# A change to a kernel

A Trainium2 kernel in Tile for eight cores. Each change is traced through the code before it is run; then its result is given, and at the end why.

## The inputs

From the reference program:

~~~python
kernel_name = 'mk_macaron_d1_jaxref_r8_2306fb'
~~~

The reference program's inputs, by name, type and shape, before any split over the cores:

~~~text
L0_attn_x: bfloat16 [1, 1024, 256]
L0_attn_w_qkv: bfloat16 [256, 768]
L0_attn_w_g: bfloat16 [256, 256]
L0_attn_w_proj: bfloat16 [256, 256]
L0_attn_gn_weight: bfloat16 [256]
L0_attn_gn_bias: bfloat16 [256]
L0_ffn_gate_w: bfloat16 [256, 768]
L0_ffn_up_w: bfloat16 [256, 768]
L0_ffn_down_w: bfloat16 [768, 256]
L0_ffn_gate_scale: bfloat16 [768]
L0_ffn_up_scale: bfloat16 [768]
L0_ffn_down_scale: bfloat16 [256]
~~~

## The kernel

This version passes the check below.

~~~python
import ml_dtypes
import numpy as np
import concourse.bass as bass
import concourse.tile as tile
from concourse import mybir
from concourse.libnrt import PhysicalAddress, get_dma_mask_from_physical, logical_to_physical_core_id
F32 = mybir.dt.float32
BF16 = mybir.dt.bfloat16
FP16 = mybir.dt.float16
I16 = mybir.dt.int16
ACTF = mybir.ActivationFunctionType
ALU = mybir.AluOpType
AX = mybir.AxisListType
ENG = mybir.EngineType
EPS = 1e-5
GROUPS = [list(range(8))]
SENDERS = [(1, 2), (3, 4, 5), (6, 7)]
def input_shard_spec():
    return {"L0_attn_x": (None, ("core_a", "core_b", "hbm"), None)}
def _core_tables():
    C, H, D, T = 256, 16, 16, 1024
    d = np.arange(C)
    j = d // 2
    dim_scale = (2.0 * j + 0.4 * C) / (1.4 * C)
    inv_freq = 1.0 / 10000.0 ** (2.0 * j / C)
    pos = np.arange(T, dtype=np.float64)[:, None]
    scale = dim_scale[None, :] ** (pos / 512.0)
    ang = inv_freq[None, :] * pos
    gamma = 1.0 - 2.0 ** (-5.0 - (d // D))
    dec = gamma[None, :] ** pos
    sgn = np.where(d % 2 == 0, -1.0, 1.0)[None, :]
    cos, sin = np.cos(ang) * scale, np.sin(ang) * scale * sgn
    qf, kf = dec * D ** -0.5, 1.0 / dec
    tab = np.concatenate([cos * kf, sin * kf, cos * qf, sin * qf], axis=1)
    earlier = np.zeros((8, 128, 7, 128))
    for r in range(8):
        for c in range(r):
            earlier[r, :, c] = np.eye(128)
    return tab.astype(ml_dtypes.bfloat16), earlier.reshape(8 * 128, 7 * 128).astype(ml_dtypes.bfloat16)
def _consts():
    p = np.arange(128)
    causal = (p[:, None] % 64 <= np.arange(64)[None, :]).astype(np.float64)
    same = (p[:, None] // 16 == p[None, :] // 16).astype(np.float64)
    pair = (p[:, None] // 32 == p[None, :] // 32).astype(np.float64)
    blk32 = ((p[:, None] % 32) // 16 == np.arange(32)[None, :] // 16).astype(np.float64)
    rest = np.concatenate([same, same / 16.0, pair, causal, blk32], axis=1)
    return np.eye(128).astype(ml_dtypes.bfloat16), rest.astype(ml_dtypes.bfloat16)
def kernel(tc, ins, outs):
    nc = tc.nc
    pid = nc.sync.partition_id()
    tab_np, earlier_np = _core_tables()
    id_np, rest_np = _consts()
    dram = dict(
        tab=nc.inline_tensor(tab_np, name="xpos_tab"),
        earlier=nc.inline_tensor(earlier_np, name="earlier_chunks"),
        ident=nc.inline_tensor(id_np, name="ident_mat"),
        rest=nc.inline_tensor(rest_np, name="const_mats"),
    )
    with (
        tc.sbuf_pool(name="sb", bufs=1) as sb,
        tc.psum_pool(name="ps", bufs=7) as ps,
        tc.psum_pool(name="pw", bufs=1) as pw,
        tc.manual_schedule(engines={ENG.PE, ENG.Activation, ENG.DVE, ENG.Pool, ENG.SP}),
    ):
        _body(tc, nc, ins, outs, pid, dram, sb, ps, pw)
def _body(tc, nc, ins, outs, pid, dram, sb, ps, pw):
    V, A, G, P, S = nc.vector, nc.scalar, nc.gpsimd, nc.tensor, nc.sync
    out = outs[0]
    x = ins["L0_attn_x"]
    def bank(shape, dt=F32, name="bank"):
        return ps.tile(shape, dt, tag="b", name=name)
    def t(shape, dt, name):
        return sb.tile(shape, dt, name=name)
    x_sb = t([128, 256], BF16, "x_sb")
    S.dma_start(out=x_sb[:], in_=x[0])
    ident = t([128, 128], BF16, "ident")
    A.dma_start(out=ident[:], in_=dram["ident"][:, :])
    wg_r = t([128, 2, 768], BF16, "wg_r")
    wu_r = t([128, 2, 768], BF16, "wu_r")
    wd_r = t([128, 6, 256], BF16, "wd_r")
    gview = ins["L0_ffn_gate_w"][:, :].rearrange("(k p) i -> p k i", p=128)
    uview = ins["L0_ffn_up_w"][:, :].rearrange("(k p) i -> p k i", p=128)
    dview = ins["L0_ffn_down_w"][:, :].rearrange("(k p) o -> p k o", p=128)
    for h in range(2):
        s = slice(h * 384, (h + 1) * 384)
        S.dma_start(out=wg_r[:, :, s], in_=gview[:, :, s])
        S.dma_start(out=wu_r[:, :, s], in_=uview[:, :, s])
    for h in range(2):
        S.dma_start(out=wd_r[:, 3 * h:3 * h + 3, :], in_=dview[:, 3 * h:3 * h + 3, :])
    wqkv = t([128, 2, 768], BF16, "wqkv")
    qview = ins["L0_attn_w_qkv"][:, :].rearrange("(k p) i -> p k i", p=128)
    S.dma_start(out=wqkv[:, :, 512:768], in_=qview[:, :, 512:768])
    S.dma_start(out=wqkv[:, :, 0:512], in_=qview[:, :, 0:512])
    wpr = t([128, 2, 256], BF16, "wpr")
    S.dma_start(out=wpr[:], in_=ins["L0_attn_w_proj"][:, :].rearrange("(k p) i -> p k i", p=128))
    gnv = t([4, 128], BF16, "gnv")
    S.dma_start(out=gnv[0:2, :], in_=ins["L0_attn_gn_weight"][:].rearrange("(a b) -> a b", b=128))
    S.dma_start(out=gnv[2:4, :], in_=ins["L0_attn_gn_bias"][:].rearrange("(a b) -> a b", b=128))
    tab = t([128, 4, 256], BF16, "tab")
    S.dma_start(out=tab[:], in_=dram["tab"][bass.ds(pid * 128, 128), :].rearrange("p (a c) -> p a c", a=4))
    cst = t([128, 480], BF16, "cst")
    S.dma_start(out=cst[:], in_=dram["rest"][:, :])
    same16, blk16, pair = (cst[:, 128 * i:128 * i + 128] for i in range(3))
    causal, blk32 = cst[:, 384:448], cst[:, 448:480]
    wgt = t([128, 2, 256], BF16, "wgt")
    S.dma_start(out=wgt[:], in_=ins["L0_attn_w_g"][:, :].rearrange("(k p) i -> p k i", p=128))
    gs_b = t([128, 768], BF16, "gs_b")
    S.dma_start(out=gs_b[:], in_=ins["L0_ffn_gate_scale"][:].unsqueeze(0).broadcast_to([128, 768]))
    ds_b = t([128, 256], BF16, "ds_b")
    S.dma_start(out=ds_b[:], in_=ins["L0_ffn_down_scale"][:].unsqueeze(0).broadcast_to([128, 256]))
    mci = t([128, 7, 128], BF16, "mci")
    S.dma_start(out=mci[:], in_=dram["earlier"][bass.ds(pid * 128, 128), :].rearrange("p (c t) -> p c t", c=7))
    epst = t([128, 1], F32, "epst")
    V.memset(epst[:], EPS)
    eps2 = t([128, 1], F32, "eps2")
    V.memset(eps2[:], EPS * EPS)
    warm = t([128, 512], BF16, "warm")
    V.memset(warm[:], 0.0)
    A.preload_act_table_set("abs_reciprocal_sqrt_and_small")
    vec = t([14, 128], BF16, "vec")
    G.dma_start(out=vec[0:6, :], in_=ins["L0_ffn_gate_scale"][:].rearrange("(a b) -> a b", b=128))
    G.dma_start(out=vec[6:12, :], in_=ins["L0_ffn_up_scale"][:].rearrange("(a b) -> a b", b=128))
    G.dma_start(out=vec[12:14, :], in_=ins["L0_ffn_down_scale"][:].rearrange("(a b) -> a b", b=128))
    mhalf = t([128, 1], F32, "mhalf")
    G.memset(mhalf[:], -0.5)
    meanm = t([128, 128], BF16, "meanm")
    G.memset(meanm[:], 1.0 / 256)
    ones = t([128, 128], BF16, "ones")
    G.memset(ones[:], 1.0)
    v_eo = t([128, 544], BF16, "v_eo")
    G.memset(v_eo[:], 0.0)
    q_eo = t([128, 544], BF16, "q_eo")
    G.memset(q_eo[:], 0.0)
    allx = []
    for h, ranks in enumerate(SENDERS):
        a = t([128, len(ranks), 256], BF16, f"allx{h}")
        G.memset(a[:], 0.0)
        allx.append(a)
    wps = pw.tile([128, 512], F32, name="wps")
    def keep_warm(n, cols=512):
        for _ in range(n):
            P.matmul(wps[:, 0:cols], lhsT=warm[:, 0:128], rhs=warm[:, 0:cols], start=True, stop=True)
    def eo(tile_):
        v = tile_[:].rearrange("p (e x) -> p e x", e=2)[:, :, 0:256]
        return v.rearrange("p e (i z) -> p e i z", z=32)[:, :, :, 0:16]
    def by_parity(ap):
        return ap.rearrange("p (i e d) -> p e i d", e=2, d=16)
    Q0 = 2.0 ** -8 * (1 + 2.0 ** -13)
    BIG = 1.5 * 2.0 ** 30
    wg_q = t([128, 2, 768], FP16, "wg_q")
    wu_q = t([128, 2, 768], FP16, "wu_q")
    wd_q = t([128, 6, 256], FP16, "wd_q")
    def q1(dst, src, eng):
        if eng is A:
            A.mul(dst, src, Q0)
        elif eng is G:
            G.tensor_scalar(dst, src, Q0, 1.0, ALU.mult, ALU.mult)
        else:
            V.tensor_scalar(dst, src, Q0, None, ALU.mult)
    def q2(dst):
        hi = dst.bitcast(I16)
        V.tensor_scalar(hi, hi, BIG, BIG, ALU.add, ALU.subtract)
    h0, h1 = slice(0, 384), slice(384, 768)
    keep_warm(7)
    st1 = t([128, 6], F32, "st1")
    V.bn_stats(st1[:], x_sb[:])
    mv1 = t([128, 2], F32, "mv1")
    V.bn_aggr(mv1[:], st1[:])
    rs1 = t([128, 1], F32, "rs1")
    A.activation(rs1[:], mv1[:, 1:2], ACTF.Abs_reciprocal_sqrt, bias=epst[:])
    A.preload_act_table_set("silu_and_others")
    xc1 = t([128, 256], BF16, "xc1")
    V.tensor_scalar(xc1[:], x_sb[:], mv1[:, 0:1], None, ALU.subtract)
    xn1 = t([128, 256], BF16, "xn1")
    V.tensor_scalar(xn1[:], xc1[:], rs1[:], None, ALU.mult)
    q1(wg_q[:, :, h0], wg_r[:, :, h0], V)
    q2(wg_q[:, :, h0])
    q1(wu_q[:, :, h0], wu_r[:, :, h0], V)
    def transposes(src, name):
        tp = bank([128, 2, 128], BF16, name)
        for m in range(2):
            P.transpose(tp[:, m, :], src[:, m * 128:(m + 1) * 128], ident[:])
        return tp
    xnp = transposes(xn1, "xnp")
    xcp = transposes(xc1, "xcp")
    xT1 = t([128, 2, 128], BF16, "xT1")
    A.copy(xT1[:], xnp[:])
    xcT = t([128, 2, 128], BF16, "xcT")
    A.copy(xcT[:], xcp[:])
    vps = bank([128, 14], BF16, "vps")
    P.transpose(vps[:], vec[:], ident[:14, :14])
    def gate_up(i, xT, nm):
        c = slice(i * 128, (i + 1) * 128)
        pg = bank([128, 128], name=f"{nm}pg{i}")
        for k in range(2):
            P.matmul(pg[:], lhsT=wg_q[:, k, c], rhs=xT[:, k, :], start=k == 0, stop=k == 1)
        pu = bank([128, 128], name=f"{nm}pu{i}")
        for k in range(2):
            P.matmul(pu[:], lhsT=wu_q[:, k, c], rhs=xT[:, k, :], start=k == 0, stop=k == 1)
        return pg, pu
    def act_gate(i, pg, sg):
        A.activation(sg[:, i, :], pg[:], ACTF.Silu, scale=vecs[:, i:i + 1])
    def fuse(i, pu, sg, fT):
        V.scalar_tensor_tensor(fT[:, i, :], pu[:], vecs[:, 6 + i:7 + i], sg[:, i, :], op0=ALU.mult, op1=ALU.mult)
    fT1 = t([128, 6, 128], BF16, "fT1")
    sg1 = t([128, 6, 128], BF16, "sg1")
    acc1 = bank([128, 2, 128], name="acc1")
    def down_T(i):
        for m in range(2):
            P.matmul(
                acc1[:, m, :], lhsT=wd_q[:, i, m * 128:(m + 1) * 128], rhs=fT1[:, i, :],
                start=i == 0 and m == 0, stop=i == 5 and m == 1,
            )
    d0, d1 = wd_q[:, 0:3, :], wd_q[:, 3:6, :]
    q2(wu_q[:, :, h0])
    q1(wg_q[:, :, h1], wg_r[:, :, h1], V)
    vecs = t([128, 14], F32, "vecs")
    V.tensor_scalar(vecs[:, 0:12], vps[:, 0:12], 256.0, None, ALU.mult)
    V.tensor_scalar(vecs[:, 12:14], vps[:, 12:14], 128.0, None, ALU.mult)
    q2(wg_q[:, :, h1])
    q1(wu_q[:, :, h1], wu_r[:, :, h1], V)
    q1(d0, wd_r[:, 0:3, :], G)
    q1(d1, wd_r[:, 3:6, :], G)
    for i in range(6):
        pg, pu = gate_up(i, xT1, "f1")
        act_gate(i, pg, sg1)
        fuse(i, pu, sg1, fT1)
        if i == 0:
            q2(wu_q[:, :, h1])
        if i == 2:
            q2(d0)
        if i == 4:
            q2(d1)
    for i in range(6):
        down_T(i)
    gps = bank([128, 4], BF16, "gps")
    P.transpose(gps[:], gnv[:], ident[:4, :4])
    keep_warm(1)
    gns = t([128, 4], F32, "gns")
    A.copy(gns[:], gps[:])
    vw = wqkv[:, :, 512:768].rearrange("p k (h d) -> p k h d", d=16)
    vsum = t([128, 2, 16], F32, "vsum")
    V.tensor_reduce(vsum[:], vw, axis=AX.X, op=ALU.add)
    vmean = t([128, 2, 16], F32, "vmean")
    G.tensor_scalar(vmean[:], vsum[:], -1.0 / 16, 1.0, ALU.mult, ALU.mult)
    for k in range(2):
        G.tensor_tensor(vw[:, k], vw[:, k], vmean[:, k].unsqueeze(2).broadcast_to([128, 16, 16]), op=ALU.add)
    dsh = t([128, 256], BF16, "dsh")
    G.tensor_scalar(dsh[:], ds_b[:], 128.0, 1.0, ALU.mult, ALU.mult)
    wds = t([128, 6, 256], BF16, "wds")
    wg2 = t([128, 2, 768], BF16, "wg2")
    gs2 = t([128, 768], BF16, "gs2")
    G.tensor_scalar(gs2[:], gs_b[:], 256.0, 1.0, ALU.mult, ALU.mult)
    def fold(j):
        k, h = j % 2, slice(384 * (j // 2), 384 * (j // 2) + 384)
        G.tensor_tensor(wg2[:, k, h], wg_q[:, k, h], gs2[:, h], op=ALU.mult)
    def scale_down(i):
        V.scalar_tensor_tensor(
            wds[:, i, :], wd_q[:, i, :], vecs[:, 6 + i:7 + i], dsh[:], op0=ALU.mult, op1=ALU.mult
        )
    wprw = t([128, 2, 256], BF16, "wprw")
    wprb = t([128, 2, 256], BF16, "wprb")
    wcw = t([128, 2, 256], BF16, "wcw")
    wcb = t([128, 2, 256], BF16, "wcb")
    for k in range(2):
        A.mul(wprw[:, k, :], wpr[:, k, :], gns[:, k:k + 1])
        A.mul(wprb[:, k, :], wpr[:, k, :], gns[:, 2 + k:3 + k])
    xa = t([128, 2, 128], BF16, "xa")
    for m in range(2):
        V.scalar_tensor_tensor(
            xa[:, m, :], acc1[:, m, :], vecs[:, 12 + m:13 + m], xcT[:, m, :], op0=ALU.mult, op1=ALU.add
        )
    mps = bank([128, 128], name="mps")
    for m in range(2):
        P.matmul(mps[:], lhsT=meanm[:], rhs=xa[:, m, :], start=m == 0, stop=m == 1)
    keep_warm(1)
    xT2 = t([128, 2, 128], BF16, "xT2")
    V.tensor_tensor(xT2[:], xa[:], mps[:].unsqueeze(1).broadcast_to([128, 2, 128]), op=ALU.subtract)
    kp = bank([128, 256], name="kp")
    for k in range(2):
        P.matmul(kp[:], lhsT=xT2[:, k, :], rhs=wqkv[:, k, 256:512], start=k == 0, stop=k == 1)
    vp = bank([128, 256], name="vp")
    for k in range(2):
        P.matmul(vp[:], lhsT=xT2[:, k, :], rhs=wqkv[:, k, 512:768], start=k == 0, stop=k == 1)
    sqe = t([128, 2, 128], BF16, "sqe")
    A.activation(sqe[:], xT2[:], ACTF.Square, scale=float((EPS / 256) ** 0.5))
    vcol = bank([128, 1], name="vcol")
    for k in range(2):
        P.matmul(vcol[:], lhsT=sqe[:, k, :], rhs=ones[:, 0:1], start=k == 0, stop=k == 1)
    qp = bank([128, 256], name="qp")
    for k in range(2):
        P.matmul(qp[:], lhsT=xT2[:, k, :], rhs=wqkv[:, k, 0:256], start=k == 0, stop=k == 1)
    def swapped(ap):
        return ap.rearrange("p (a two) -> p a two", two=2)[:, :, ::-1]
    def pairs(ap):
        return ap.rearrange("p (a two) -> p a two", two=2)
    q_sb = t([128, 256], BF16, "q_sb")
    q_sw = t([128, 256], BF16, "q_sw")
    A.copy(q_sb[:], qp[:])
    gp = bank([128, 256], name="gp")
    for k in range(2):
        P.matmul(gp[:], lhsT=xT2[:, k, :], rhs=wgt[:, k, :], start=k == 0, stop=k == 1)
    keep_warm(1)
    psum = t([128, 2], F32, "psum")
    V.tensor_reduce(psum[:], wpr[:], axis=AX.X, op=ALU.add)
    pmean = t([128, 2], F32, "pmean")
    V.tensor_scalar(pmean[:], psum[:], 1.0 / 256, None, ALU.mult)
    kt1 = t([128, 256], BF16, "kt1")
    kt2 = t([128, 256], BF16, "kt2")
    krow = t([128, 256], BF16, "krow")
    V.tensor_mul(kt1[:], kp[:], tab[:, 0, :])
    ve2 = t([128, 1], F32, "ve2")
    V.tensor_scalar(ve2[:], vcol[:], 1.0 / EPS, EPS, ALU.mult, ALU.add)
    rsq2 = t([128, 1], F32, "rsq2")
    V.reciprocal(rsq2[:], ve2[:])
    V.tensor_mul(pairs(kt2[:]), swapped(kp[:]), pairs(tab[:, 1, :]))
    rs2 = t([128, 1], F32, "rs2")
    G.tensor_tensor(rs2[:], ve2[:], mhalf[:], op=ALU.pow)
    fold(0)
    V.tensor_add(krow[:], kt1[:], kt2[:])
    A.mul(eo(v_eo), by_parity(vp[:]), rsq2[:])
    A.copy(pairs(q_sw[:]), swapped(qp[:]))
    def state(dst, rows):
        for i in range(4):
            for m in range(2):
                for e in range(2):
                    o = m * 128 + 32 * i
                    P.matmul(
                        dst[32 * i:32 * i + 32, m, :], lhsT=krow[rows, o:o + 32],
                        rhs=v_eo[rows, e * 256 + o:e * 256 + o + 32], start=e == 0, stop=e == 1,
                    )
    ktp = transposes(krow, "ktp")
    up = bank([128, 2, 32], name="up")
    state(up, slice(0, 128))
    ua = bank([128, 2, 32], name="ua")
    state(ua, slice(0, 64))
    qt1 = t([128, 256], BF16, "qt1")
    qt2 = t([128, 256], BF16, "qt2")
    V.tensor_mul(qt1[:], q_sb[:], tab[:, 2, :])
    V.tensor_mul(qt2[:], q_sw[:], tab[:, 3, :])
    V.tensor_add(eo(q_eo), by_parity(qt1[:]), by_parity(qt2[:]))
    ub = t([128, 64], BF16, "ub")
    V.tensor_mul(
        ub[:].rearrange("p (m d) -> p m d", m=2), up[:], blk32.unsqueeze(1).broadcast_to([128, 2, 32])
    )
    def center_proj(k):
        for dst, c in ((wcw, k), (wcb, 2 + k)):
            V.tensor_scalar(
                dst[:, k, :], wpr[:, k, :], pmean[:, k:k + 1], gns[:, c:c + 1], ALU.subtract, ALU.mult
            )
    center_proj(0)
    kT = t([128, 2, 128], BF16, "kT")
    A.copy(kT[:], ktp[:])
    uas = t([128, 2, 32], BF16, "uas")
    A.copy(uas[:], ua[:])
    sgr = t([128, 256], BF16, "sgr")
    A.activation(sgr[:], gp[:], ACTF.Silu, scale=rs2[:])
    allu = t([128, 8, 64], BF16, "allu")
    with tc.collective(replica_groups=GROUPS, shared_outs=[allu[:]], sems=1) as cc:
        (recv,) = cc.sems
        inc = cc.remote_dma_broadcast_einops(allu[:], ub[:], remote_sem=recv, repeat="R p f -> S p R f")
        cc.wait_inc(recv, inc, acquire=[allu[:]])
    pbu = t([128, 2, 128], BF16, "pbu")
    for m in range(2):
        G.tensor_tensor(
            pbu[:, m, :].rearrange("p (j d) -> p j d", j=4),
            uas[:, m, :].unsqueeze(1).broadcast_to([128, 4, 32]),
            same16.rearrange("p (j d) -> p j d", j=4), op=ALU.mult,
        )
    keep_warm(1)
    qeoT = t([128, 2, 2, 128], BF16, "qeoT")
    for e in range(2):
        qtp = bank([128, 2, 128], BF16, f"qtp{e}")
        for m in range(2):
            P.transpose(qtp[:, m, :], q_eo[:, e * 256 + m * 128:e * 256 + (m + 1) * 128], ident[:])
        V.tensor_copy(qeoT[:, :, e, :], qtp[:])
    center_proj(1)
    sgp = transposes(sgr, "sgp")
    sgT = t([128, 2, 128], BF16, "sgT")
    A.copy(sgT[:], sgp[:])
    keep_warm(2)
    halves = [slice(0, 64), slice(64, 128)]
    scs = []
    for i in range(4):
        r = slice(32 * i, 32 * i + 32)
        sc = bank([128, 4, 64], name=f"sc{i}")
        for h in halves:
            for m in range(2):
                P.matmul(sc[h, 2 * m:2 * m + 2, :], lhsT=kT[r, m, h], rhs=qeoT[r, m, :, h], start=True, stop=True)
        scs.append(sc)
    cb = causal.unsqueeze(1).broadcast_to([128, 4, 64])
    scm = [t([128, 4, 64], BF16, f"scm{i}") for i in range(4)]
    scr = [None, None] + [t([128, 4, 64], BF16, f"scr{i}") for i in (2, 3)]
    V.tensor_mul(scm[0][:], scs[0][:], cb)
    A.copy(scr[2][:], scs[2][:])
    G.tensor_tensor(scm[2][:], scr[2][:], cb, op=ALU.mult)
    V.tensor_mul(scm[1][:], scs[1][:], cb)
    A.copy(scr[3][:], scs[3][:])
    V.tensor_mul(scm[3][:], scr[3][:], cb)
    A.preload_act_table_set("abs_reciprocal_sqrt_and_small")
    for j in range(1, 4):
        fold(j)
    pp = bank([128, 2, 32], name="pp")
    for c in range(7):
        P.matmul(pp[:], lhsT=mci[:, c, :], rhs=allu[:, c, :], start=c == 0, stop=c == 6)
    pb = t([128, 2, 128], BF16, "pb")
    V.tensor_mul(
        pb[:].rearrange("p m (j d) -> p m j d", j=4),
        pp[:].unsqueeze(2).broadcast_to([128, 2, 4, 32]),
        pair.rearrange("p (j d) -> p j d", j=4).unsqueeze(1).broadcast_to([128, 2, 4, 32]),
    )
    scale_down(0)
    ys = [bank([128, 2, 64], name=f"y{h}") for h in range(2)]
    def y_local(i):
        for m in range(2):
            for e in range(2):
                o = m * 128 + 32 * i
                for h, rows in enumerate(halves):
                    P.matmul(
                        ys[h][32 * i:32 * i + 32, m, :], lhsT=v_eo[rows, e * 256 + o:e * 256 + o + 32],
                        rhs=scm[i][rows, 2 * m + e, :], start=m == 0 and e == 0, stop=False,
                    )
    y_local(0)
    y_local(1)
    var = bank([128, 2, 128], name="var")
    for k in range(2):
        P.matmul(
            var[:], lhsT=ones[:], rhs=sqe[:, k, :].unsqueeze(1).broadcast_to([128, 2, 128]),
            start=k == 0, stop=False,
        )
    x2T = bank([128, 2, 128], name="x2T")
    P.matmul(x2T[:], lhsT=ident[:], rhs=xT2[:], start=True, stop=False)
    y_local(3)
    y_local(2)
    for m in range(2):
        for e in range(2):
            P.matmul(
                ys[1][:, m, :], lhsT=pbu[:, m, :], rhs=qeoT[:, m, e, halves[1]], start=False, stop=False
            )
    for h in range(2):
        for m in range(2):
            for e in range(2):
                P.matmul(
                    ys[h][:, m, :], lhsT=pb[:, m, :], rhs=qeoT[:, m, e, halves[h]],
                    start=False, stop=m == 1 and e == 1,
                )
    ysq = t([128, 2, 128], BF16, "ysq")
    ysw = t([128, 2, 128], BF16, "ysw")
    for h, rows in enumerate(halves):
        A.activation(ysq[:, :, rows], ys[h][:], ACTF.Square)
    for h in (1, 0):
        V.tensor_mul(ysw[:, :, halves[h]], ys[h][:], sgT[:, :, halves[h]])
    scale_down(1)
    accR = [bank([128, 128], name=f"accR{c}") for c in range(2)]
    def rows_add(lhsT, w, stop=False):
        for c in range(2):
            P.matmul(accR[c][:], lhsT=lhsT, rhs=w[:, c * 128:(c + 1) * 128], start=False, stop=stop)
    def cols_add(w, rhs, stop=False):
        for m in range(2):
            for k in range(2):
                P.matmul(
                    x2T[:, m, :], lhsT=w[:, k, m * 128:(m + 1) * 128], rhs=rhs[:, k, :],
                    start=False, stop=stop and m == 1 and k == 1,
                )
    for c in range(2):
        P.matmul(accR[c][:], lhsT=xa[:, c, :], rhs=ident[:], start=True, stop=False)
    cols_add(wcb, sgT)
    P.matmul(var[:], lhsT=blk16, rhs=ysq[:], start=False, stop=True)
    for k in range(2):
        rows_add(sgT[:, k, :], wprb[:, k, :])
    keep_warm(2)
    rsg = t([128, 2, 128], BF16, "rsg")
    A.activation(rsg[:], var[:], ACTF.Abs_reciprocal_sqrt, bias=eps2[:])
    og = t([128, 2, 128], BF16, "og")
    V.tensor_mul(og[:], ysw[:], rsg[:])
    scale_down(2)
    cols_add(wcw, og, stop=True)
    sq3 = t([128, 2, 128], BF16, "sq3")
    A.activation(sq3[:], x2T[:], ACTF.Square, scale=1.0 / 16)
    x3 = t([128, 2, 128], BF16, "x3")
    V.tensor_copy(x3[:], x2T[:])
    scale_down(3)
    for k in range(2):
        rows_add(og[:, k, :], wprw[:, k, :])
    keep_warm(1)
    var3 = bank([128, 128], name="var3")
    for k in range(2):
        P.matmul(var3[:], lhsT=ones[:], rhs=sq3[:, k, :], start=k == 0, stop=k == 1)
    keep_warm(2)
    rs3 = t([128, 128], BF16, "rs3")
    A.activation(rs3[:], var3[:], ACTF.Abs_reciprocal_sqrt, bias=epst[:])
    A.preload_act_table_set("silu_and_others")
    xT3 = t([128, 2, 128], BF16, "xT3")
    V.tensor_mul(xT3[:], x3[:], rs3[:].unsqueeze(1).broadcast_to([128, 2, 128]))
    for i in (4, 5):
        scale_down(i)
    fT2 = t([128, 6, 128], BF16, "fT2")
    sg2 = t([128, 6, 128], BF16, "sg2")
    for j in range(3):
        two = slice(2 * j, 2 * j + 2)
        pg = bank([128, 2, 128], name=f"f2pg{j}")
        pu = bank([128, 2, 128], name=f"f2pu{j}")
        for dst, w in ((pg, wg2), (pu, wu_q)):
            for i in range(2):
                c = slice(256 * j + 128 * i, 256 * j + 128 * i + 128)
                for k in range(2):
                    P.matmul(dst[:, i, :], lhsT=w[:, k, c], rhs=xT3[:, k, :], start=k == 0, stop=k == 1)
        A.activation(sg2[:, two, :], pg[:], ACTF.Silu)
        V.tensor_mul(fT2[:, two, :], pu[:], sg2[:, two, :])
    for i in range(6):
        rows_add(fT2[:, i, :], wds[:, i, :], stop=i == 5)
    fin = t([128, 256], BF16, "fin")
    A.activation(fin[:, 0:128], accR[0][:], ACTF.Identity, bias=mv1[:, 0:1])
    V.tensor_scalar(fin[:, 128:256], accR[1][:], mv1[:, 0:1], None, ALU.add)
    S.dma_start(out=out[0, 0:128, :], in_=fin[:])
    with tc.collective(
        replica_groups=GROUPS, shared_outs=[a[:] for a in allx], sems=len(SENDERS)
    ) as cc:
        for arm in tc.SwitchCoreId([ENG.Pool], n=256):
            rank = arm.logical % 8
            first = arm.logical - rank
            def phys(r):
                return logical_to_physical_core_id(first + r, arm.node_id_4, trn_type="TRN2")
            def mask(r):
                return get_dma_mask_from_physical(phys(r), phys(0))
            if rank == 0:
                cc.wait_entry_barrier(synchronizes=[a[:] for a in allx])
                for h, ranks in enumerate(SENDERS):
                    total = sum(bin(mask(r)).count("1") for r in ranks)
                    cc.wait_inc(cc.sems[h], total, acquire=[allx[h][:]])
            else:
                pa = PhysicalAddress.from_phys(phys(0), node_id=arm.node_id_4)
                for h, ranks in enumerate(SENDERS):
                    if rank in ranks:
                        cc.remote_dma(
                            allx[h][:, rank - ranks[0], :], fin[:], remote_sem=cc.sems[h], pid=pa.pnc,
                            routing_id=pa.rid, dma_engine_mask=mask(rank),
                        )
    for h, ranks in enumerate(SENDERS):
        rows = slice(128 * ranks[0], 128 * ranks[-1] + 128)
        S.dma_start(out=out[0, rows, :].rearrange("(r p) f -> p r f", p=128), in_=allx[h][:])
~~~

## The check

Each version is built for the chip and then run in the instruction-level simulator with its race detector on. The run must end, and the outputs must be finite and agree with the reference within bounds. A version can fail by a data race, a semaphore race, a deadlock, NaN or inf, wrong values, a read of memory that it has not written, or a refusal by the build. The simulator fills memory that was never written with NaN and refuses most reads of bytes that still belong to an earlier tile. Tile gives a tile its slot at its first write; tiles of one tag take their slots in the order in which the code first writes them, while other ready work may be reordered; a deadlock over slots is found when the kernel is built. The race detector takes semaphore waits and drains, with what follows from them, as order. Queue order serves between TensorE's matmuls and transposes, except in the row-tile case below; on another engine it does not order a compute instruction's write after an earlier compute instruction's read, whatever the distance. It also counts as data races, when nothing orders them, two engines on one PSUM bank and 32-partition quadrant, reads included; two matmuls from different row tiles of one tiling mode into one bank and quadrant; and two Pool instructions in which different Q7 cores both read or both write the same 16 partitions, the cores being counted from each operand's start partition. A wait on an engine's compute instruction covers its earlier compute instructions. Most reads of SBUF or PSUM bytes last written under another tensor's name are refused, padding included.

## Change 1, to the kernel above

~~~diff
--- before.py
+++ after.py
@@ -30,7 +30,7 @@
     dec = gamma[None, :] ** pos
     sgn = np.where(d % 2 == 0, -1.0, 1.0)[None, :]
     cos, sin = np.cos(ang) * scale, np.sin(ang) * scale * sgn
-    qf, kf = dec * D ** -0.5, 1.0 / dec
+    qf, kf = dec * D ** -0.5, EPS / dec
     tab = np.concatenate([cos * kf, sin * kf, cos * qf, sin * qf], axis=1)
     earlier = np.zeros((8, 128, 7, 128))
     for r in range(8):
@@ -87,15 +87,15 @@
         S.dma_start(out=wu_r[:, :, s], in_=uview[:, :, s])
     for h in range(2):
         S.dma_start(out=wd_r[:, 3 * h:3 * h + 3, :], in_=dview[:, 3 * h:3 * h + 3, :])
+    gnv = t([6, 128], BF16, "gnv")
+    S.dma_start(out=gnv[0:2, :], in_=ins["L0_attn_gn_weight"][:].rearrange("(a b) -> a b", b=128))
+    S.dma_start(out=gnv[2:4, :], in_=ins["L0_attn_gn_bias"][:].rearrange("(a b) -> a b", b=128))
     wqkv = t([128, 2, 768], BF16, "wqkv")
     qview = ins["L0_attn_w_qkv"][:, :].rearrange("(k p) i -> p k i", p=128)
     S.dma_start(out=wqkv[:, :, 512:768], in_=qview[:, :, 512:768])
     S.dma_start(out=wqkv[:, :, 0:512], in_=qview[:, :, 0:512])
     wpr = t([128, 2, 256], BF16, "wpr")
     S.dma_start(out=wpr[:], in_=ins["L0_attn_w_proj"][:, :].rearrange("(k p) i -> p k i", p=128))
-    gnv = t([4, 128], BF16, "gnv")
-    S.dma_start(out=gnv[0:2, :], in_=ins["L0_attn_gn_weight"][:].rearrange("(a b) -> a b", b=128))
-    S.dma_start(out=gnv[2:4, :], in_=ins["L0_attn_gn_bias"][:].rearrange("(a b) -> a b", b=128))
     tab = t([128, 4, 256], BF16, "tab")
     S.dma_start(out=tab[:], in_=dram["tab"][bass.ds(pid * 128, 128), :].rearrange("p (a c) -> p a c", a=4))
     cst = t([128, 480], BF16, "cst")
@@ -110,31 +110,34 @@
     S.dma_start(out=ds_b[:], in_=ins["L0_ffn_down_scale"][:].unsqueeze(0).broadcast_to([128, 256]))
     mci = t([128, 7, 128], BF16, "mci")
     S.dma_start(out=mci[:], in_=dram["earlier"][bass.ds(pid * 128, 128), :].rearrange("p (c t) -> p c t", c=7))
-    epst = t([128, 1], F32, "epst")
-    V.memset(epst[:], EPS)
-    eps2 = t([128, 1], F32, "eps2")
-    V.memset(eps2[:], EPS * EPS)
     warm = t([128, 512], BF16, "warm")
     V.memset(warm[:], 0.0)
-    A.preload_act_table_set("abs_reciprocal_sqrt_and_small")
-    vec = t([14, 128], BF16, "vec")
+    def eps_rows(value, name):
+        hi = float(np.asarray(value, ml_dtypes.bfloat16))
+        rows = []
+        for i, part in enumerate((hi, value - hi)):
+            r = t([1, 128], BF16, f"{name}{i}")
+            V.memset(r[:], part)
+            rows.append(r)
+        return rows
+    eps1_rows, eps2_rows = eps_rows(EPS, "eps1r"), eps_rows(EPS * EPS, "eps2r")
+    A.preload_act_table_set("silu_and_others")
+    vec = t([12, 128], BF16, "vec")
     G.dma_start(out=vec[0:6, :], in_=ins["L0_ffn_gate_scale"][:].rearrange("(a b) -> a b", b=128))
     G.dma_start(out=vec[6:12, :], in_=ins["L0_ffn_up_scale"][:].rearrange("(a b) -> a b", b=128))
-    G.dma_start(out=vec[12:14, :], in_=ins["L0_ffn_down_scale"][:].rearrange("(a b) -> a b", b=128))
-    mhalf = t([128, 1], F32, "mhalf")
-    G.memset(mhalf[:], -0.5)
+    G.dma_start(out=gnv[4:6, :], in_=ins["L0_ffn_down_scale"][:].rearrange("(a b) -> a b", b=128))
     meanm = t([128, 128], BF16, "meanm")
     G.memset(meanm[:], 1.0 / 256)
     ones = t([128, 128], BF16, "ones")
     G.memset(ones[:], 1.0)
     v_eo = t([128, 544], BF16, "v_eo")
-    G.memset(v_eo[:], 0.0)
+    V.memset(v_eo[:], 0.0)
     q_eo = t([128, 544], BF16, "q_eo")
-    G.memset(q_eo[:], 0.0)
+    V.memset(q_eo[:], 0.0)
     allx = []
     for h, ranks in enumerate(SENDERS):
         a = t([128, len(ranks), 256], BF16, f"allx{h}")
-        G.memset(a[:], 0.0)
+        V.memset(a[:], 0.0)
         allx.append(a)
     wps = pw.tile([128, 512], F32, name="wps")
     def keep_warm(n, cols=512):
@@ -157,9 +160,9 @@
             G.tensor_scalar(dst, src, Q0, 1.0, ALU.mult, ALU.mult)
         else:
             V.tensor_scalar(dst, src, Q0, None, ALU.mult)
-    def q2(dst):
+    def q2(dst, eng=V):
         hi = dst.bitcast(I16)
-        V.tensor_scalar(hi, hi, BIG, BIG, ALU.add, ALU.subtract)
+        eng.tensor_scalar(hi, hi, BIG, BIG, ALU.add, ALU.subtract)
     h0, h1 = slice(0, 384), slice(384, 768)
     keep_warm(7)
     st1 = t([128, 6], F32, "st1")
@@ -167,28 +170,24 @@
     mv1 = t([128, 2], F32, "mv1")
     V.bn_aggr(mv1[:], st1[:])
     rs1 = t([128, 1], F32, "rs1")
-    A.activation(rs1[:], mv1[:, 1:2], ACTF.Abs_reciprocal_sqrt, bias=epst[:])
-    A.preload_act_table_set("silu_and_others")
+    G.tensor_scalar(rs1[:], mv1[:, 1:2], EPS, -0.5, ALU.add, ALU.pow)
     xc1 = t([128, 256], BF16, "xc1")
     V.tensor_scalar(xc1[:], x_sb[:], mv1[:, 0:1], None, ALU.subtract)
     xn1 = t([128, 256], BF16, "xn1")
     V.tensor_scalar(xn1[:], xc1[:], rs1[:], None, ALU.mult)
-    q1(wg_q[:, :, h0], wg_r[:, :, h0], V)
-    q2(wg_q[:, :, h0])
-    q1(wu_q[:, :, h0], wu_r[:, :, h0], V)
     def transposes(src, name):
         tp = bank([128, 2, 128], BF16, name)
         for m in range(2):
             P.transpose(tp[:, m, :], src[:, m * 128:(m + 1) * 128], ident[:])
         return tp
+    vps = bank([128, 12], BF16, "vps")
+    P.transpose(vps[:], vec[:], ident[:12, :12])
     xnp = transposes(xn1, "xnp")
     xcp = transposes(xc1, "xcp")
     xT1 = t([128, 2, 128], BF16, "xT1")
     A.copy(xT1[:], xnp[:])
     xcT = t([128, 2, 128], BF16, "xcT")
     A.copy(xcT[:], xcp[:])
-    vps = bank([128, 14], BF16, "vps")
-    P.transpose(vps[:], vec[:], ident[:14, :14])
     def gate_up(i, xT, nm):
         c = slice(i * 128, (i + 1) * 128)
         pg = bank([128, 128], name=f"{nm}pg{i}")
@@ -212,45 +211,45 @@
                 start=i == 0 and m == 0, stop=i == 5 and m == 1,
             )
     d0, d1 = wd_q[:, 0:3, :], wd_q[:, 3:6, :]
+    q1(wg_q[:, :, h0], wg_r[:, :, h0], V)
+    vecs = t([128, 14], F32, "vecs")
+    V.tensor_scalar(vecs[:, 0:12], vps[:], 256.0, None, ALU.mult)
+    q2(wg_q[:, :, h0])
+    q1(wu_q[:, :, h0], wu_r[:, :, h0], V)
     q2(wu_q[:, :, h0])
-    q1(wg_q[:, :, h1], wg_r[:, :, h1], V)
-    vecs = t([128, 14], F32, "vecs")
-    V.tensor_scalar(vecs[:, 0:12], vps[:, 0:12], 256.0, None, ALU.mult)
-    V.tensor_scalar(vecs[:, 12:14], vps[:, 12:14], 128.0, None, ALU.mult)
-    q2(wg_q[:, :, h1])
+    q1(wg_q[:, :, h1], wg_r[:, :, h1], G)
     q1(wu_q[:, :, h1], wu_r[:, :, h1], V)
     q1(d0, wd_r[:, 0:3, :], G)
-    q1(d1, wd_r[:, 3:6, :], G)
+    q2(d0, G)
+    gps = bank([128, 6], BF16, "gps")
+    gns = t([128, 4], F32, "gns")
     for i in range(6):
         pg, pu = gate_up(i, xT1, "f1")
         act_gate(i, pg, sg1)
+        if i == 5:
+            q1(d1, wd_r[:, 3:6, :], A)
+            q2(d1)
         fuse(i, pu, sg1, fT1)
         if i == 0:
+            q2(wg_q[:, :, h1])
             q2(wu_q[:, :, h1])
-        if i == 2:
-            q2(d0)
-        if i == 4:
-            q2(d1)
+    P.transpose(gps[:], gnv[:], ident[:6, :6])
     for i in range(6):
         down_T(i)
-    gps = bank([128, 4], BF16, "gps")
-    P.transpose(gps[:], gnv[:], ident[:4, :4])
-    keep_warm(1)
-    gns = t([128, 4], F32, "gns")
-    A.copy(gns[:], gps[:])
+    A.copy(gns[:], gps[:, 0:4])
+    A.mul(vecs[:, 12:14], gps[:, 4:6], 128.0)
     vw = wqkv[:, :, 512:768].rearrange("p k (h d) -> p k h d", d=16)
     vsum = t([128, 2, 16], F32, "vsum")
-    V.tensor_reduce(vsum[:], vw, axis=AX.X, op=ALU.add)
     vmean = t([128, 2, 16], F32, "vmean")
-    G.tensor_scalar(vmean[:], vsum[:], -1.0 / 16, 1.0, ALU.mult, ALU.mult)
-    for k in range(2):
+    def center_v(k):
+        V.tensor_reduce(vsum[:, k], vw[:, k], axis=AX.X, op=ALU.add)
+        G.tensor_scalar(vmean[:, k], vsum[:, k], -1.0 / 16, 1.0, ALU.mult, ALU.mult)
         G.tensor_tensor(vw[:, k], vw[:, k], vmean[:, k].unsqueeze(2).broadcast_to([128, 16, 16]), op=ALU.add)
+    center_v(0)
     dsh = t([128, 256], BF16, "dsh")
-    G.tensor_scalar(dsh[:], ds_b[:], 128.0, 1.0, ALU.mult, ALU.mult)
     wds = t([128, 6, 256], BF16, "wds")
     wg2 = t([128, 2, 768], BF16, "wg2")
     gs2 = t([128, 768], BF16, "gs2")
-    G.tensor_scalar(gs2[:], gs_b[:], 256.0, 1.0, ALU.mult, ALU.mult)
     def fold(j):
         k, h = j % 2, slice(384 * (j // 2), 384 * (j // 2) + 384)
         G.tensor_tensor(wg2[:, k, h], wg_q[:, k, h], gs2[:, h], op=ALU.mult)
@@ -264,7 +263,6 @@
     wcb = t([128, 2, 256], BF16, "wcb")
     for k in range(2):
         A.mul(wprw[:, k, :], wpr[:, k, :], gns[:, k:k + 1])
-        A.mul(wprb[:, k, :], wpr[:, k, :], gns[:, 2 + k:3 + k])
     xa = t([128, 2, 128], BF16, "xa")
     for m in range(2):
         V.scalar_tensor_tensor(
@@ -273,23 +271,28 @@
     mps = bank([128, 128], name="mps")
     for m in range(2):
         P.matmul(mps[:], lhsT=meanm[:], rhs=xa[:, m, :], start=m == 0, stop=m == 1)
+    center_v(1)
+    G.tensor_scalar(gs2[:], gs_b[:], 256.0, 1.0, ALU.mult, ALU.mult)
+    G.tensor_scalar(dsh[:], ds_b[:], 128.0, 1.0, ALU.mult, ALU.mult)
     keep_warm(1)
     xT2 = t([128, 2, 128], BF16, "xT2")
     V.tensor_tensor(xT2[:], xa[:], mps[:].unsqueeze(1).broadcast_to([128, 2, 128]), op=ALU.subtract)
     kp = bank([128, 256], name="kp")
     for k in range(2):
         P.matmul(kp[:], lhsT=xT2[:, k, :], rhs=wqkv[:, k, 256:512], start=k == 0, stop=k == 1)
-    vp = bank([128, 256], name="vp")
-    for k in range(2):
-        P.matmul(vp[:], lhsT=xT2[:, k, :], rhs=wqkv[:, k, 512:768], start=k == 0, stop=k == 1)
     sqe = t([128, 2, 128], BF16, "sqe")
     A.activation(sqe[:], xT2[:], ACTF.Square, scale=float((EPS / 256) ** 0.5))
+    qp = bank([128, 256], name="qp")
+    for k in range(2):
+        P.matmul(qp[:], lhsT=xT2[:, k, :], rhs=wqkv[:, k, 0:256], start=k == 0, stop=k == 1)
     vcol = bank([128, 1], name="vcol")
-    for k in range(2):
-        P.matmul(vcol[:], lhsT=sqe[:, k, :], rhs=ones[:, 0:1], start=k == 0, stop=k == 1)
-    qp = bank([128, 256], name="qp")
-    for k in range(2):
-        P.matmul(qp[:], lhsT=xT2[:, k, :], rhs=wqkv[:, k, 0:256], start=k == 0, stop=k == 1)
+    for i, r in enumerate(eps2_rows):
+        P.matmul(vcol[:], lhsT=r[:], rhs=ones[0:1, 0:1], start=i == 0, stop=False)
+    vp = bank([128, 256], name="vp")
+    for k in range(2):
+        P.matmul(vp[:], lhsT=xT2[:, k, :], rhs=wqkv[:, k, 512:768], start=k == 0, stop=k == 1)
+    for k in range(2):
+        P.matmul(vcol[:], lhsT=sqe[:, k, :], rhs=ones[:, 0:1], start=False, stop=k == 1)
     def swapped(ap):
         return ap.rearrange("p (a two) -> p a two", two=2)[:, :, ::-1]
     def pairs(ap):
@@ -302,21 +305,20 @@
         P.matmul(gp[:], lhsT=xT2[:, k, :], rhs=wgt[:, k, :], start=k == 0, stop=k == 1)
     keep_warm(1)
     psum = t([128, 2], F32, "psum")
-    V.tensor_reduce(psum[:], wpr[:], axis=AX.X, op=ALU.add)
     pmean = t([128, 2], F32, "pmean")
-    V.tensor_scalar(pmean[:], psum[:], 1.0 / 256, None, ALU.mult)
+    V.tensor_reduce(psum[:, 0:1], wpr[:, 0], axis=AX.X, op=ALU.add)
     kt1 = t([128, 256], BF16, "kt1")
     kt2 = t([128, 256], BF16, "kt2")
     krow = t([128, 256], BF16, "krow")
     V.tensor_mul(kt1[:], kp[:], tab[:, 0, :])
-    ve2 = t([128, 1], F32, "ve2")
-    V.tensor_scalar(ve2[:], vcol[:], 1.0 / EPS, EPS, ALU.mult, ALU.add)
     rsq2 = t([128, 1], F32, "rsq2")
-    V.reciprocal(rsq2[:], ve2[:])
+    V.reciprocal(rsq2[:], vcol[:])
     V.tensor_mul(pairs(kt2[:]), swapped(kp[:]), pairs(tab[:, 1, :]))
     rs2 = t([128, 1], F32, "rs2")
-    G.tensor_tensor(rs2[:], ve2[:], mhalf[:], op=ALU.pow)
+    G.tensor_scalar(rs2[:], rsq2[:], EPS, 0.5, ALU.mult, ALU.pow)
     fold(0)
+    for k in range(2):
+        G.tensor_scalar(wprb[:, k, :], wpr[:, k, :], gns[:, 2 + k:3 + k], 1.0, ALU.mult, ALU.mult)
     V.tensor_add(krow[:], kt1[:], kt2[:])
     A.mul(eo(v_eo), by_parity(vp[:]), rsq2[:])
     A.copy(pairs(q_sw[:]), swapped(qp[:]))
@@ -343,12 +345,11 @@
     V.tensor_mul(
         ub[:].rearrange("p (m d) -> p m d", m=2), up[:], blk32.unsqueeze(1).broadcast_to([128, 2, 32])
     )
-    def center_proj(k):
-        for dst, c in ((wcw, k), (wcb, 2 + k)):
-            V.tensor_scalar(
-                dst[:, k, :], wpr[:, k, :], pmean[:, k:k + 1], gns[:, c:c + 1], ALU.subtract, ALU.mult
-            )
-    center_proj(0)
+    V.tensor_reduce(psum[:, 1:2], wpr[:, 1], axis=AX.X, op=ALU.add)
+    def center_proj(dst, k, c):
+        V.tensor_scalar(
+            dst[:, k, :], wpr[:, k, :], pmean[:, k:k + 1], gns[:, c:c + 1], ALU.subtract, ALU.mult
+        )
     kT = t([128, 2, 128], BF16, "kT")
     A.copy(kT[:], ktp[:])
     uas = t([128, 2, 32], BF16, "uas")
@@ -367,14 +368,15 @@
             uas[:, m, :].unsqueeze(1).broadcast_to([128, 4, 32]),
             same16.rearrange("p (j d) -> p j d", j=4), op=ALU.mult,
         )
-    keep_warm(1)
     qeoT = t([128, 2, 2, 128], BF16, "qeoT")
     for e in range(2):
         qtp = bank([128, 2, 128], BF16, f"qtp{e}")
         for m in range(2):
             P.transpose(qtp[:, m, :], q_eo[:, e * 256 + m * 128:e * 256 + (m + 1) * 128], ident[:])
         V.tensor_copy(qeoT[:, :, e, :], qtp[:])
-    center_proj(1)
+    V.tensor_scalar(pmean[:], psum[:], 1.0 / 256, None, ALU.mult)
+    center_proj(wcb, 0, 2)
+    center_proj(wcb, 1, 3)
     sgp = transposes(sgr, "sgp")
     sgT = t([128, 2, 128], BF16, "sgT")
     A.copy(sgT[:], sgp[:])
@@ -400,6 +402,13 @@
     A.preload_act_table_set("abs_reciprocal_sqrt_and_small")
     for j in range(1, 4):
         fold(j)
+    ys = [bank([128, 2, 64], name=f"y{h}") for h in range(2)]
+    for m in range(2):
+        for e in range(2):
+            P.matmul(
+                ys[1][:, m, :], lhsT=pbu[:, m, :], rhs=qeoT[:, m, e, halves[1]],
+                start=m == 0 and e == 0, stop=False,
+            )
     pp = bank([128, 2, 32], name="pp")
     for c in range(7):
         P.matmul(pp[:], lhsT=mci[:, c, :], rhs=allu[:, c, :], start=c == 0, stop=c == 6)
@@ -409,8 +418,9 @@
         pp[:].unsqueeze(2).broadcast_to([128, 2, 4, 32]),
         pair.rearrange("p (j d) -> p j d", j=4).unsqueeze(1).broadcast_to([128, 2, 4, 32]),
     )
+    center_proj(wcw, 0, 0)
+    center_proj(wcw, 1, 1)
     scale_down(0)
-    ys = [bank([128, 2, 64], name=f"y{h}") for h in range(2)]
     def y_local(i):
         for m in range(2):
             for e in range(2):
@@ -418,25 +428,23 @@
                 for h, rows in enumerate(halves):
                     P.matmul(
                         ys[h][32 * i:32 * i + 32, m, :], lhsT=v_eo[rows, e * 256 + o:e * 256 + o + 32],
-                        rhs=scm[i][rows, 2 * m + e, :], start=m == 0 and e == 0, stop=False,
+                        rhs=scm[i][rows, 2 * m + e, :], start=h == 0 and m == 0 and e == 0, stop=False,
                     )
     y_local(0)
     y_local(1)
     var = bank([128, 2, 128], name="var")
+    for i, r in enumerate(eps2_rows):
+        P.matmul(
+            var[:], lhsT=r[:], rhs=ones[0:1, :].unsqueeze(1).broadcast_to([1, 2, 128]),
+            start=i == 0, stop=False,
+        )
     for k in range(2):
         P.matmul(
             var[:], lhsT=ones[:], rhs=sqe[:, k, :].unsqueeze(1).broadcast_to([128, 2, 128]),
-            start=k == 0, stop=False,
+            start=False, stop=False,
         )
-    x2T = bank([128, 2, 128], name="x2T")
-    P.matmul(x2T[:], lhsT=ident[:], rhs=xT2[:], start=True, stop=False)
     y_local(3)
     y_local(2)
-    for m in range(2):
-        for e in range(2):
-            P.matmul(
-                ys[1][:, m, :], lhsT=pbu[:, m, :], rhs=qeoT[:, m, e, halves[1]], start=False, stop=False
-            )
     for h in range(2):
         for m in range(2):
             for e in range(2):
@@ -444,6 +452,8 @@
                     ys[h][:, m, :], lhsT=pb[:, m, :], rhs=qeoT[:, m, e, halves[h]],
                     start=False, stop=m == 1 and e == 1,
                 )
+    x2T = bank([128, 2, 128], name="x2T")
+    P.matmul(x2T[:], lhsT=ident[:], rhs=xT2[:], start=True, stop=False)
     ysq = t([128, 2, 128], BF16, "ysq")
     ysw = t([128, 2, 128], BF16, "ysw")
     for h, rows in enumerate(halves):
@@ -470,7 +480,7 @@
         rows_add(sgT[:, k, :], wprb[:, k, :])
     keep_warm(2)
     rsg = t([128, 2, 128], BF16, "rsg")
-    A.activation(rsg[:], var[:], ACTF.Abs_reciprocal_sqrt, bias=eps2[:])
+    A.activation(rsg[:], var[:], ACTF.Abs_reciprocal_sqrt)
     og = t([128, 2, 128], BF16, "og")
     V.tensor_mul(og[:], ysw[:], rsg[:])
     scale_down(2)
@@ -484,11 +494,13 @@
         rows_add(og[:, k, :], wprw[:, k, :])
     keep_warm(1)
     var3 = bank([128, 128], name="var3")
-    for k in range(2):
-        P.matmul(var3[:], lhsT=ones[:], rhs=sq3[:, k, :], start=k == 0, stop=k == 1)
+    for i, r in enumerate(eps1_rows):
+        P.matmul(var3[:], lhsT=r[:], rhs=ones[0:1, :], start=i == 0, stop=False)
+    for k in range(2):
+        P.matmul(var3[:], lhsT=ones[:], rhs=sq3[:, k, :], start=False, stop=k == 1)
     keep_warm(2)
     rs3 = t([128, 128], BF16, "rs3")
-    A.activation(rs3[:], var3[:], ACTF.Abs_reciprocal_sqrt, bias=epst[:])
+    A.activation(rs3[:], var3[:], ACTF.Abs_reciprocal_sqrt)
     A.preload_act_table_set("silu_and_others")
     xT3 = t([128, 2, 128], BF16, "xT3")
     V.tensor_mul(xT3[:], x3[:], rs3[:].unsqueeze(1).broadcast_to([128, 2, 128]))
~~~

### Trace

1. Hunks in order.
- Key table: `kf` becomes `EPS / dec`.
- `gnv` becomes [6,128] and its DMA moves up; its rows 4:6 come from a G DMA.
- `epst`, `eps2` and `mhalf` go; four [1,128] bf16 rows arrive; `vec` shrinks to 12 rows; the memsets of `v_eo`, `q_eo` and `allx` move to V.
- `q2` takes an engine; `rs1` moves to G.
- `vps` shrinks to [128,12] and is transposed first.
- Weight quantisation is redistributed over V, G and A; `gps` is [128,6] and written before `acc1`.
- V centring is split by `k`; `gs2`, `dsh` move down; `wprb` moves to G.
- Projection order becomes kp, qp, vcol, vp; `ve2` disappears.
- `center_proj` is split into single calls.
- The `pbu` matmuls now open `ys[1]`; `y_local` start depends on `h`; `x2T` is written later.
- `var` and `var3` gain K=1 epsilon matmuls, and the activation biases go.

2. Does the key scaling cancel? Formerly `ve2 = vcol/EPS + EPS`, with `sqe` carrying EPS/256, so `ve2 = mean + EPS` and `rsq2 = 1/(mean+EPS)`. Now `vcol = EPS*EPS + EPS*mean`, so `rsq2` is larger by 1/EPS. `A.mul(eo(v_eo), ..., rsq2[:])` makes v larger by 1e5, while keys are smaller by 1e5. Each use of k meets v once: `state` (krow times v_eo) and scores times v_eo. The products are unchanged. `rs2 = (rsq2*EPS)^0.5 = (mean+EPS)^-0.5`, the old value. Range: 1/dec reaches about (32/31)^1023, near 1e14; with 1e-5 this is 1e9, and v near 1e5, all inside bf16 exponents. Closed.

3. Are the epsilon rows right? `hi` is the bf16 value and `value - hi` the remainder, so the two K=1 products with `ones[0:1, ...]` sum to about EPS or EPS². lhsT [1,128] yields 128 output partitions. For `vcol`, `start=i == 0` on the first row, then False; the K=128 matmuls accumulate with `start=False`. The rhs `ones[0:1, 0:1]` is G's memset under the name `ones`; the rows are V's memsets. `var` rhs broadcasts to [1,2,128], matching its 256 columns, so every column's bit is set by the starting matmul. `var3` is the same with 128 columns. The removed biases were exactly EPS² and EPS. With the bias counted in, `var` and `var3` keep their values; `vcol` is the EPS*EPS + EPS*mean of step 2.

4. Do K=1 and K=128 matmuls into one bank count as different row tiles of one mode? Both epsilon rows sit at partition 0, so they share one tile; the following matmuls use the full 128 rows, another mode. The rule names tiles of one mode only. The Trainium skill's PSUM page puts writes of TensorE in issue order, since MATMULs complete in program order. Closed.

5. `ys[1]` start flags. First writer: `lhsT=pbu[:, m, :]`, 128 output partitions, `start=m == 0 and e == 0`. At m=0,e=0 the bits of the whole bank clear on four quadrants and columns 0:64 are written; m=0,e=1 adds; m=1,e=0 finds clear bits and overwrites columns 64:128; m=1,e=1 adds. Then y_local(0), h=1, writes quadrant 0 with start False and adds. For y_local(1), (3), (2) the same. `ys[0]` starts for each i at m=0,e=0 in its own quadrant; for m=1 bits are clear, so it overwrites. `pb` matmuls add last with stop. The Trainium skill's PSUM page clears by bank × written quadrants, and no later start touches `ys[1]`. Row tiles: rows 64:128 feed only `ys[1]`, rows 0:64 only `ys[0]`; the full-height matmul is another mode. Correct sums.

6. Slots. Is a cycle possible with seven banks? Order: vps, xnp, xcp, pairs pg/pu, gps, acc1, mps, kp, qp, vcol, vp, gp, ktp, up, ua, qtp0, qtp1, sgp, sc0..3, y1, pp, y0, var, x2T, accR0, accR1, var3. At `ktp`, held: at most qp, vp, gp and itself, four, since krow comes after V's reads of kp and vcol; `mps` is freed by xT2. `up` needs a fifth at most. At `accR1`: y1, y0, var, x2T, accR0, accR1 are six, with pp freed by `pb`. `var3` follows reads of y0 and y1. At y1 and pp, four sc banks plus two make six; `sgp` is freed by A.copy. In the FFN, accR0 and accR1 leave five for pg/pu pairs. At `gps` and `acc1`, pg5 and pu5 may remain, with earlier pairs freed by A and V without needing them. No cycle.

7. Cross-engine waits in the first FFN. V: q1(wg h0), vecs (needs vps, which PE transposes before xnp), q2, q1(wu h0), q2, q1(wu h1), then fuse(0), q2(wg h1) waiting for G's q1, q2(wu h1). gate_up(0..2) use h0 and gate_up(3) needs h1; V reaches it after fuse(0) only. G: rs1 waits on mv1, then q1(wg h1), q1(d0), q2(d0,G); nothing there waits on the FFN. At i=5: A does act_gate(5), then q1(d1); V waits in q2(d1), then fuse(5); PE then down_T. A waits only on pg5 and on the DMA of `wd_r`. No loop.

8. Values of the moved quantisation. BIG = 1.5·2^30 has an fp32 step of 128, so int16 bits round to multiples of 128. On G this relies on fp32 arithmetic; the skill's GPSIMD page says the ordinary elementwise path computes in fp32, the exact integer add being TENSOR_TENSOR only. `A.mul` for d1 forms the same product and writes fp16. All q1/q2 pairs cover h0, h1, d0, d1 once. Whether Pool accepts int16 with `pow` or these immediates is not stated outright; Pool already did `ALU.pow` and two-immediate tensor_scalar.

9. `gnv` and `vecs`. Rows 0:2 weight, 2:4 bias, 4:6 down scale; all six are written before the transpose with `ident[:6, :6]`. `gps[:, 4:6]` times 128 lands in `vecs[:, 12:14]`; `xa` reads `12+m`. `vecs[:, 0:12]` gets `vps[:]`. `gns` is columns 0:4, with bias at `2+k`. The bf16 transposes have even counts, 6 and 12. G never reads PSUM: `wprb` takes wpr and gns, `rs2` takes rsq2, `rs1` takes mv1, all SBUF.

10. Were `vsum`, `pmean`, `wcw` ready? center_v(0) and center_v(1) each reduce [128,16,16] to [128,16] and are both issued before vp's matmuls. psum columns 0 and 1 are both written before `pmean`. wcb is filled for k=0,1 before `cols_add(wcb, sgT)`; wcw before `cols_add(wcw, og)`. gs2 precedes fold(0), dsh precedes scale_down(0). Closed.

11. `allx` memset on V against remote writes. Does Pool's entry signal follow them? Pool sends `ub`, which V writes after the memsets, and a wait on V's instruction covers earlier ones. The last collective is later on Pool, so its readiness follows the memsets. v_eo and q_eo padding is still zeroed before A and V fill them.

12. Activation sets. The first load is now silu, and `rs1` no longer needs the reciprocal root; Square and Copy run before the `abs_reciprocal_sqrt_and_small` preload as earlier. `rsg` and `rs3` come after it.

13. Weighing: no failing step appears. The riskiest new access is the opening of `ys[1]` by the `pbu` matmuls; `start=h == 0 and m == 0 and e == 0` in `y_local` keeps its sum. Residual doubt lies with Pool's int16 rounding and with K=1 accumulation beside K=128. The forecast is a pass.

Verdict before the run: it passes the check (chance of passing: 82 in 100).

### Result

The version was refused by the build.

~~~text
AssertionError: tensor_scalar on nc.gpsimd: op0=add and op1=pow must each be one of bypass, add, subtract, mult, max, min, is_equal, is_gt, is_ge, is_le, is_lt, the Pool engine's TENSOR_SCALAR op set (neuron-cc: NCC_IXCG966 "Instruction engine check failed (Pool)"; a bit-vector op pair is a Vector-engine-only form there, NCC_IBIR766). not_equal and the bit-vector ops run on nc.vector.tensor_scalar; divide, pow, mod and abs_max on neither engine's tensor_scalar
~~~

## Trying a fix

Step 8 named the risk (`pow` on Pool) but dismissed it because Pool already used `ALU.pow`. That use was `tensor_tensor`; the message's op0=add, op1=pow is `rs1`'s `tensor_scalar`. `rs2` has the same slip. Both need permitted arithmetic, then `tensor_tensor` pow with exponent tiles.

~~~diff
--- before.py
+++ after.py
@@ -129,4 +129,8 @@
     meanm = t([128, 128], BF16, "meanm")
     G.memset(meanm[:], 1.0 / 256)
+    mhalf = t([128, 1], F32, "mhalf")
+    G.memset(mhalf[:], -0.5)
+    phalf = t([128, 1], F32, "phalf")
+    G.memset(phalf[:], 0.5)
     ones = t([128, 128], BF16, "ones")
     G.memset(ones[:], 1.0)
@@ -171,5 +175,7 @@
     V.bn_aggr(mv1[:], st1[:])
     rs1 = t([128, 1], F32, "rs1")
-    G.tensor_scalar(rs1[:], mv1[:, 1:2], EPS, -0.5, ALU.add, ALU.pow)
+    ve1 = t([128, 1], F32, "ve1")
+    G.tensor_scalar(ve1[:], mv1[:, 1:2], EPS, 1.0, ALU.add, ALU.mult)
+    G.tensor_tensor(rs1[:], ve1[:], mhalf[:], op=ALU.pow)
     xc1 = t([128, 256], BF16, "xc1")
     V.tensor_scalar(xc1[:], x_sb[:], mv1[:, 0:1], None, ALU.subtract)
@@ -316,5 +322,7 @@
     V.tensor_mul(pairs(kt2[:]), swapped(kp[:]), pairs(tab[:, 1, :]))
     rs2 = t([128, 1], F32, "rs2")
-    G.tensor_scalar(rs2[:], rsq2[:], EPS, 0.5, ALU.mult, ALU.pow)
+    iv2 = t([128, 1], F32, "iv2")
+    G.tensor_scalar(iv2[:], rsq2[:], EPS, 1.0, ALU.mult, ALU.mult)
+    G.tensor_tensor(rs2[:], iv2[:], phalf[:], op=ALU.pow)
     fold(0)
     for k in range(2):
~~~

Both refused pairs become add/mult or mult/mult, and the power takes the `tensor_tensor` form the passing kernel built. Values stay the same; four [128,1] tiles are added, all in SBUF, and no new engine wait loop arises. The refusal came early in the build, so later lines are untested: `q2(d0, G)` on int16 and the K=1 matmuls carry most of the remaining risk. Chance of passing: 77 in 100.

The patched version passed the check.

The run confirms that both power lines build in the new form, and that `q2(d0, G)` and the K=1 matmuls pass; it was not run on a chip. The patch cures the fault for the check. It gives up the single-instruction form of `rs1` and `rs2` and brings `mhalf` back. The added EPS could equally stand on V, whose `tensor_scalar` takes add. No hunk was tested alone. Only `rs1`'s pair was refused in the run: the build stopped there, and `rs2`'s mult with pow falls under the same rule of the message.

## Why change 1 failed

The rule that decides is per instruction and per engine: an op allowed in one Pool instruction need not be allowed in another. It comes from the refusal itself, which gives the Pool set and rules the power out of `tensor_scalar` on either engine. Before the change, `A.activation(rs1[:], ...)` took the first root, and the exponent of `rs2` was the tensor `mhalf`.

On a chip. The build refuses this version, so no program exists and nothing reaches a chip.

The trace in hindsight. Step 8 went wrong at "Pool already did `ALU.pow` and two-immediate tensor_scalar." Those are two facts about two instructions. In the first kernel every two-immediate Pool `tensor_scalar` used mult with mult. The memset tile `mhalf`, kept only to supply an exponent, hinted that an immediate exponent might not be available.

Step 8 also left the question open, "not stated outright", and later steps moved on: step 9 checked `rs1` and `rs2` only for PSUM access. Step 13 named the int16 rounding as the Pool doubt, although add and subtract are in the message's set, and that line stands unchanged in the patched version, which passed.

Step 2's algebra for `rs2` holds. Step 12 is too broad in saying that Square runs before the `abs_reciprocal_sqrt_and_small` preload: the Squares for `ysq` and `sq3` follow it, before and after the change. This played no part in the refusal.

Step 5's flags, step 6's slots and step 11's memset order concern lines that the patch leaves alone, and the patched version passed.

To carry over. When a change moves arithmetic to another engine or another instruction, or folds a tensor operand into an immediate, check each op against the set allowed for that exact instruction on that engine: `pow` in Pool's `tensor_tensor` does not license `pow` in `tensor_scalar`, on Pool or on V.
